# DLRM tower in raw Bass: one-hot matmul lookup for seven small tables, indirect gathers for the rest, pairwise products and a pipelined MLP tail over four phases

A Trainium2 kernel in raw Bass, reviewed for correctness before it was run.

## The reference

~~~python
import numpy as np
import jax
import jax.numpy as jnp
def _softmax(x, axis=-1):
    return jax.nn.softmax(x, axis=axis)
def _gelu(x):
    return jax.nn.gelu(x, approximate=True)
def _silu(x):
    return jax.nn.silu(x)
def _sigmoid(x):
    return jax.nn.sigmoid(x)
def _layernorm(x, axis=-1, eps=1e-05):
    m = jnp.mean(x, axis=axis, keepdims=True)
    v = jnp.var(x, axis=axis, keepdims=True)
    return (x - m) / jnp.sqrt(v + eps)
def _scatter_add(tgt, idx, src, axis=0):
    return tgt.at[idx].add(src)
def _segment_sum(src, seg, n):
    return jax.ops.segment_sum(src, seg, n)
kernel_name = 'mk_dlrm_tower_d1_rec_r8_b48892'
def setup_inputs(seed: int=0):
    np.random.seed(seed)
    _w = jnp.asarray
    def _rec_inputs():
        import jax
        import jax.numpy as jnp
        _tk = jax.random.key(seed)
        ids = jnp.stack([jax.random.randint(jax.random.fold_in(_tk, 200 + f), (2048,), 0, v, jnp.int32) for f, v in enumerate([1000, 1000, 12500, 1250, 12500, 1250, 125000, 1000, 1000, 1250, 1000, 1250, 1000, 1000, 1000, 1250, 1000, 1000, 12500, 12500, 1000, 12500, 1000, 12500, 1250, 12500])], axis=1)
        tbl_0 = 0.05 * jax.random.normal(jax.random.fold_in(_tk, 500 + 0), (1000, 128), jnp.float32)
        tbl_1 = 0.05 * jax.random.normal(jax.random.fold_in(_tk, 500 + 1), (1000, 128), jnp.float32)
        tbl_2 = 0.05 * jax.random.normal(jax.random.fold_in(_tk, 500 + 2), (12500, 128), jnp.float32)
        tbl_3 = 0.05 * jax.random.normal(jax.random.fold_in(_tk, 500 + 3), (1250, 128), jnp.float32)
        tbl_4 = 0.05 * jax.random.normal(jax.random.fold_in(_tk, 500 + 4), (12500, 128), jnp.float32)
        tbl_5 = 0.05 * jax.random.normal(jax.random.fold_in(_tk, 500 + 5), (1250, 128), jnp.float32)
        tbl_6 = 0.05 * jax.random.normal(jax.random.fold_in(_tk, 500 + 6), (125000, 128), jnp.float32)
        tbl_7 = 0.05 * jax.random.normal(jax.random.fold_in(_tk, 500 + 7), (1000, 128), jnp.float32)
        tbl_8 = 0.05 * jax.random.normal(jax.random.fold_in(_tk, 500 + 8), (1000, 128), jnp.float32)
        tbl_9 = 0.05 * jax.random.normal(jax.random.fold_in(_tk, 500 + 9), (1250, 128), jnp.float32)
        tbl_10 = 0.05 * jax.random.normal(jax.random.fold_in(_tk, 500 + 10), (1000, 128), jnp.float32)
        tbl_11 = 0.05 * jax.random.normal(jax.random.fold_in(_tk, 500 + 11), (1250, 128), jnp.float32)
        tbl_12 = 0.05 * jax.random.normal(jax.random.fold_in(_tk, 500 + 12), (1000, 128), jnp.float32)
        tbl_13 = 0.05 * jax.random.normal(jax.random.fold_in(_tk, 500 + 13), (1000, 128), jnp.float32)
        tbl_14 = 0.05 * jax.random.normal(jax.random.fold_in(_tk, 500 + 14), (1000, 128), jnp.float32)
        tbl_15 = 0.05 * jax.random.normal(jax.random.fold_in(_tk, 500 + 15), (1250, 128), jnp.float32)
        tbl_16 = 0.05 * jax.random.normal(jax.random.fold_in(_tk, 500 + 16), (1000, 128), jnp.float32)
        tbl_17 = 0.05 * jax.random.normal(jax.random.fold_in(_tk, 500 + 17), (1000, 128), jnp.float32)
        tbl_18 = 0.05 * jax.random.normal(jax.random.fold_in(_tk, 500 + 18), (12500, 128), jnp.float32)
        tbl_19 = 0.05 * jax.random.normal(jax.random.fold_in(_tk, 500 + 19), (12500, 128), jnp.float32)
        tbl_20 = 0.05 * jax.random.normal(jax.random.fold_in(_tk, 500 + 20), (1000, 128), jnp.float32)
        tbl_21 = 0.05 * jax.random.normal(jax.random.fold_in(_tk, 500 + 21), (12500, 128), jnp.float32)
        tbl_22 = 0.05 * jax.random.normal(jax.random.fold_in(_tk, 500 + 22), (1000, 128), jnp.float32)
        tbl_23 = 0.05 * jax.random.normal(jax.random.fold_in(_tk, 500 + 23), (12500, 128), jnp.float32)
        tbl_24 = 0.05 * jax.random.normal(jax.random.fold_in(_tk, 500 + 24), (1250, 128), jnp.float32)
        tbl_25 = 0.05 * jax.random.normal(jax.random.fold_in(_tk, 500 + 25), (12500, 128), jnp.float32)
        _rk = jax.random.fold_in(_tk, 7)
        r_dense_features = -0.000292821 + 1.00034 * jax.random.normal(jax.random.fold_in(_rk, 101), (2048, 128), jnp.float32)
        W_top1 = 0.0405887 * jax.random.normal(jax.random.fold_in(_tk, 801), (607, 512), jnp.float32)
        W_top2 = 0.0441942 * jax.random.normal(jax.random.fold_in(_tk, 802), (512, 256), jnp.float32)
        W_top3 = 0.0625 * jax.random.normal(jax.random.fold_in(_tk, 803), (256, 1), jnp.float32)
        b_top1 = jnp.zeros((512,), jnp.float32)
        b_top2 = jnp.zeros((256,), jnp.float32)
        return (r_dense_features, ids, tbl_0, tbl_1, tbl_2, tbl_3, tbl_4, tbl_5, tbl_6, tbl_7, tbl_8, tbl_9, tbl_10, tbl_11, tbl_12, tbl_13, tbl_14, tbl_15, tbl_16, tbl_17, tbl_18, tbl_19, tbl_20, tbl_21, tbl_22, tbl_23, tbl_24, tbl_25, W_top1, b_top1, W_top2, b_top2, W_top3)
    r_dense_features, ids, tbl_0, tbl_1, tbl_2, tbl_3, tbl_4, tbl_5, tbl_6, tbl_7, tbl_8, tbl_9, tbl_10, tbl_11, tbl_12, tbl_13, tbl_14, tbl_15, tbl_16, tbl_17, tbl_18, tbl_19, tbl_20, tbl_21, tbl_22, tbl_23, tbl_24, tbl_25, W_top1, b_top1, W_top2, b_top2, W_top3 = _rec_inputs()
    def _L0_rec_setup():
        import jax, jax.numpy as jnp
        import numpy as np
        F = 26
        _TRIU_I, _TRIU_J = np.triu_indices(F + 1, k=1)
        key = jax.random.key(seed)
        k1, k2 = jax.random.split(key)
        B, D = (4096, 128)
        dense_features = jax.random.normal(k1, (B, D), dtype=jnp.float32)
        sparse_features = jax.random.normal(k2, (B, F, D), dtype=jnp.float32)
        return {'dense_features': dense_features, 'sparse_features': sparse_features}
    _L0_rec_all = _L0_rec_setup()
    _L0_rec_in = {k: v for k, v in _L0_rec_all.items() if k in ()}
    del _L0_rec_all
    return {'r_dense_features': r_dense_features, 'ids': ids, 'tbl_0': tbl_0, 'tbl_1': tbl_1, 'tbl_2': tbl_2, 'tbl_3': tbl_3, 'tbl_4': tbl_4, 'tbl_5': tbl_5, 'tbl_6': tbl_6, 'tbl_7': tbl_7, 'tbl_8': tbl_8, 'tbl_9': tbl_9, 'tbl_10': tbl_10, 'tbl_11': tbl_11, 'tbl_12': tbl_12, 'tbl_13': tbl_13, 'tbl_14': tbl_14, 'tbl_15': tbl_15, 'tbl_16': tbl_16, 'tbl_17': tbl_17, 'tbl_18': tbl_18, 'tbl_19': tbl_19, 'tbl_20': tbl_20, 'tbl_21': tbl_21, 'tbl_22': tbl_22, 'tbl_23': tbl_23, 'tbl_24': tbl_24, 'tbl_25': tbl_25, 'W_top1': W_top1, 'b_top1': b_top1, 'W_top2': W_top2, 'b_top2': b_top2, 'W_top3': W_top3}
def reference(r_dense_features, ids, tbl_0, tbl_1, tbl_2, tbl_3, tbl_4, tbl_5, tbl_6, tbl_7, tbl_8, tbl_9, tbl_10, tbl_11, tbl_12, tbl_13, tbl_14, tbl_15, tbl_16, tbl_17, tbl_18, tbl_19, tbl_20, tbl_21, tbl_22, tbl_23, tbl_24, tbl_25, W_top1, b_top1, W_top2, b_top2, W_top3):
    import jax
    import jax.numpy as jnp
    def _L0_rec_ref(dense_features, sparse_features):
        import jax, jax.numpy as jnp
        import numpy as np
        F = 26
        _TRIU_I, _TRIU_J = np.triu_indices(F + 1, k=1)
        combined = jnp.concatenate([dense_features[:, None, :], sparse_features], axis=1)
        interactions = jnp.einsum('bfd,bgd->bfg', combined, combined)
        interactions_flat = interactions[:, _TRIU_I, _TRIU_J]
        return jnp.concatenate([dense_features, interactions_flat], axis=1)
    e = jnp.stack([tbl_0[ids[:, 0]], tbl_1[ids[:, 1]], tbl_2[ids[:, 2]], tbl_3[ids[:, 3]], tbl_4[ids[:, 4]], tbl_5[ids[:, 5]], tbl_6[ids[:, 6]], tbl_7[ids[:, 7]], tbl_8[ids[:, 8]], tbl_9[ids[:, 9]], tbl_10[ids[:, 10]], tbl_11[ids[:, 11]], tbl_12[ids[:, 12]], tbl_13[ids[:, 13]], tbl_14[ids[:, 14]], tbl_15[ids[:, 15]], tbl_16[ids[:, 16]], tbl_17[ids[:, 17]], tbl_18[ids[:, 18]], tbl_19[ids[:, 19]], tbl_20[ids[:, 20]], tbl_21[ids[:, 21]], tbl_22[ids[:, 22]], tbl_23[ids[:, 23]], tbl_24[ids[:, 24]], tbl_25[ids[:, 25]]], axis=1)
    z = _L0_rec_ref(r_dense_features, e)
    z = z.reshape(z.shape[0], -1)
    h = jnp.concatenate([z, r_dense_features], axis=1)
    h = jnp.maximum(h @ W_top1 + b_top1, 0.0)
    h = jnp.maximum(h @ W_top2 + b_top2, 0.0)
    y = h @ W_top3
    return y
_drawn_inputs = setup_inputs
def setup_inputs(seed=0):
    import zlib
    import numpy as np
    out = dict(_drawn_inputs(seed))
    spreads = {'b_top1': (0.0, 0.1), 'b_top2': (0.0, 0.1)}
    factors = {}
    for name, (base, spread) in spreads.items():
        noise = np.random.default_rng([zlib.crc32(name.encode()), seed]).standard_normal(out[name].shape)
        drawn = base * np.exp(spread * noise) if base else spread * noise
        out[name] = jnp.asarray(drawn.astype(out[name].dtype))
    for name, factor in factors.items():
        out[name] = (out[name] * factor).astype(out[name].dtype)
    return out
~~~

## The kernel

A first version; none has passed the check yet.

The kernel processes 2048 samples in four phases of 512. Seven 1000-row tables are held in SBUF as three bf16 parts and looked up by one-hot matmuls, while the other nineteen features arrive by indirect DMA. PE transposes put features on columns, matmuls over groups of four samples form all pairwise products, and transposes turn those into the first MLP layer's input. Each phase's MLP tail is interleaved with the next phase's lookups, and hand-counted semaphores order the five engines.

~~~python
from contextlib import ExitStack
import concourse.bass as bass
from concourse import mybir
F32 = mybir.dt.float32
F16 = mybir.dt.float16
BF16 = mybir.dt.bfloat16
I32 = mybir.dt.int32
ALU = mybir.AluOpType
ACT = mybir.ActivationFunctionType
P = 128
BATCH, D = 2048, 128
VOCAB = [1000, 1000, 12500, 1250, 12500, 1250, 125000, 1000, 1000, 1250, 1000, 1250, 1000,
         1000, 1000, 1250, 1000, 1000, 12500, 12500, 1000, 12500, 1000, 12500, 1250, 12500]
H1, H2 = 512, 256
SLOTS = len(VOCAB) + 1
COLS = SLOTS - 1
PAIRS = SLOTS * COLS // 2
PAIR_START = [c * COLS - c * (c - 1) // 2 for c in range(COLS)]
PICKED = [7, 8, 10, 12, 14, 16, 17]
NX = len(PICKED)
ROWS = 1000
VP, VQ = 125, ROWS // 125
assert all(VOCAB[f] == ROWS for f in PICKED)
PARTS = 3
BATCHES = [(0, 1), (4, 1), (10, 2), (19, 1), (23, 1)]
NB = len(BATCHES)
ARRIVING = [s + k * step for s, step in BATCHES for k in range(4)]
NG = len(ARRIVING) - 1
assert sorted(ARRIVING + [f + 1 for f in PICKED]) == list(range(SLOTS))
TILES = BATCH // P
TP = 4
PHASES = TILES // TP
NS = TP * P
GT = P // 4
GROUPS = TP * GT
PITCH = 32
KZ = PAIRS // 3
M1, M2 = H1 // P, H2 // P
U_Z, U_ZT, U_H1, U_H2, U_Y = 0, 7, 10, 14, 16
USES = 17
EMPTIED = ((USES + 1) // 2, USES // 2)
CHUNKS = [range(0, 4), range(4, 7), range(7, 10), range(10, 12), range(12, 14), range(14, 16),
          range(16, 17)]
assert len(CHUNKS) <= NX
def evens(k):
    return (k + 1) // 2
def odds(k):
    return k // 2
def dlrm_tower(nc, dense, ids, tables, w1_in, b1_in, w2_in, b2_in, w3_in, out):
    with ExitStack() as ctx:
        def sb(name, shape, dt):
            return ctx.enter_context(nc.sbuf_tensor(name, shape, dt))
        def psum(name, shape):
            return ctx.enter_context(nc.psum_tensor(name, shape, F32))
        def sem(name):
            return ctx.enter_context(nc.semaphore(name))
        ident = sb("ident", [P, P], F32)
        ident16 = sb("ident16", [P, P], F16)
        vocab_i = sb("vocab_i", [P, VQ], I32)
        vocab_f = sb("vocab_f", [P, VQ], F32)
        ids_all = sb("ids_all", [P, TILES, len(VOCAB)], I32)
        ids16 = sb("ids16", [P, NX, TILES], F16)
        ids_phase = sb("ids_phase", [P, NX, TP], F16)
        ids_tile = sb("ids_tile", [P, TP, len(VOCAB)], I32)
        arrived = sb("arrived", [P, TP, NB * 4, D], F32)
        cols = sb("cols", [P, TP, P, PITCH], F32)
        prod = sb("prod", [P, COLS, GROUPS], F32)
        pairs = sb("pairs", [P, 4, PAIRS], F32)
        pairs_t = sb("pairs_t", [P, 3, NS], F32)
        dense_t = sb("dense_t", [P, NS], F32)
        ids_wide = sb("ids_wide", [P, 2, NS], F16)
        onehot = sb("onehot", [P, 2, VQ, NS], BF16)
        table = sb("table", [P, NX, PARTS, VQ * D], BF16)
        w1 = sb("w1", [P, 4, M1, P], F32)
        w2 = sb("w2", [P, M1, M2, P], F32)
        w3 = sb("w3", [P, M2], F32)
        b1 = sb("b1", [P, M1], F32)
        b2 = sb("b2", [P, M2], F32)
        y_all = sb("y_all", [P, TILES], F32)
        spare = prod[:].rearrange("p c g -> p (c g)")
        h1 = spare[:, 0:M1 * NS].rearrange("p (m s) -> p m s", m=M1)
        h2 = spare[:, M1 * NS:(M1 + M2) * NS].rearrange("p (m s) -> p m s", m=M2)
        w1_raw = spare[:, 0:5 * H1].rearrange("p (k h) -> p k h", k=5)
        w2_raw = pairs_t[:].rearrange("p k s -> p (k s)")[:, 0:M1 * H2].rearrange("p (m h) -> p m h", m=M1)
        table_raw = arrived[:, TP - 1, 0:2 * VQ, :].rearrange("p (i q) d -> p i (q d)", i=2)
        rest = pairs[:].rearrange("p j k -> p (j k)")[:, 0:VQ * D]
        ps_ids = psum("ps_ids", [P, NS])
        ps_pick = psum("ps_pick", [P, NS])
        ps_tr = psum("ps_tr", [P, 2, 4 * P])
        ps_prod = psum("ps_prod", [P, 4, 4, P])
        s_raw = [sem("s_raw0"), sem("s_raw1")]
        s_hi = sem("s_hi")
        s_rest = sem("s_rest")
        s_mid = sem("s_mid")
        s_lo = sem("s_lo")
        s_ids = sem("s_ids")
        s_ids16 = sem("s_ids16")
        s_ident = sem("s_ident")
        s_ident0 = sem("s_ident0")
        s_const = sem("s_const")
        s_w_raw = sem("s_w_raw")
        s_w = sem("s_w")
        s_phase = sem("s_phase")
        s_idt = [sem(f"s_idt{t}") for t in range(TP)]
        s_dense = [sem(f"s_dense{t}") for t in range(TP)]
        s_rows = [sem(f"s_rows{t}") for t in range(TP)]
        s_wide_ps = sem("s_wide_ps")
        s_wide = sem("s_wide")
        s_onehot = sem("s_onehot")
        s_pick = sem("s_pick")
        s_picked = sem("s_picked")
        s_tr = sem("s_tr")
        s_cols = [sem("s_cols_v"), sem("s_cols_s")]
        s_prod_ps = sem("s_prod_ps")
        s_prod = [sem("s_prod_v"), sem("s_prod_s")]
        s_dense_t = sem("s_dense_t")
        s_tail_ps = sem("s_tail_ps")
        s_tail = [sem("s_tail_v"), sem("s_tail_s")]
        s_out = sem("s_out")
        ids_rows = ids.rearrange("(p t) f -> p t f", t=TILES)
        dense_rows = dense.rearrange("(p t) d -> p t d", t=TILES)
        def batch_columns(t, b):
            s0, step = BATCHES[b]
            return cols[:, t, :, s0:s0 + 3 * step + 1:step].rearrange("d p s -> d s p")
        def empty_batch(copy, t, b, done):
            k = t * NB + b
            copy(batch_columns(t, b), ps_tr[:, k % 2, :].rearrange("d (s p) -> d s p", s=4)).then_inc(done, 1)
        def empty_products(copy, t, h, done):
            b = 2 * (h % 2)
            g = t * GT + 8 * h
            for j in range(4):
                at = slice(32 * j, 32 * j + 32)
                for_j = ps_prod[at, b:b + 2, :, j * COLS:(j + 1) * COLS].rearrange("r b g c -> r (b g) c")
                last = copy(prod[at, :, g:g + 8].rearrange("r c g -> r g c"), for_j)
            last.then_inc(done, 1)
        def empty_pairs(copy, u, done):
            bank = ps_prod[:, u % 4].rearrange("g c (j r) -> g c j r", j=4)
            for c in range(4 * u, min(4 * u + 4, COLS)):
                start, n = PAIR_START[c], COLS - c
                last = copy(pairs[:, :, start:start + n], bank[:, c % 4, :, c + 1:SLOTS])
            last.then_inc(done, 1)
        def empty_pairs_t(copy, u, done):
            bank = ps_prod[0:KZ, u % 4]
            copy(pairs_t[0:KZ, u - U_ZT, :].rearrange("k (g j) -> k j g", j=4), bank).then_inc(done, 1)
        block = ctx.enter_context(nc.Block())
        @block.sync
        def _(sp):
            sp.dma_start(ids_all[:], ids_rows).then_inc(s_ids, 16)
            def load_tile(n, t, first):
                if not first:
                    sp.wait_ge(s_rows[t], 16 * NG * n)
                sp.dma_start(ids_tile[:, t, :], ids_rows[:, n * TP + t, :]).then_inc(s_idt[t], 16)
                if not first:
                    sp.wait_ge(s_tr, (n - 1) * TP * NB + (t + 1) * NB)
                elif t == TP - 1:
                    sp.wait_ge(s_lo, NX)
                sp.dma_start(arrived[:, t, 0, :], dense_rows[:, n * TP + t, :]).then_inc(s_dense[t], 16)
            load_tile(0, 0, True)
            for i in range(NX):
                if i >= 2:
                    sp.wait_ge(s_rest, i - 1)
                sp.dma_start(table_raw[0:VP, i % 2, :],
                             tables[PICKED[i]].rearrange("(p q) d -> p (q d)", q=VQ)).then_inc(s_raw[i % 2], 16)
                if i < TP - 2:
                    load_tile(0, i + 1, True)
                if i == 3:
                    sp.dma_start(w1_raw[:, 0, :], w1_in[0:D, :]).then_inc(s_w_raw, 16)
                    sp.dma_start(w1_raw[:, 1, :], w1_in[D + PAIRS:, :]).then_inc(s_w_raw, 16)
                    sp.dma_start(w1_raw[0:KZ, 2:5, :],
                                 w1_in[D:D + PAIRS, :].rearrange("(k p) h -> p k h", p=KZ)).then_inc(s_w_raw, 16)
                    sp.dma_start(w2_raw, w2_in.rearrange("(p m) h -> p m h", m=M1)).then_inc(s_w_raw, 16)
                    sp.dma_start(w3[:], w3_in.rearrange("(p m) o -> p (m o)", m=M2)).then_inc(s_w_raw, 16)
                    sp.dma_start(b1[:], b1_in.rearrange("(p m) -> p m", m=M1)).then_inc(s_w_raw, 16)
                    sp.dma_start(b2[:], b2_in.rearrange("(p m) -> p m", m=M2)).then_inc(s_w_raw, 16)
            load_tile(0, TP - 1, True)
            with sp.Fori(1, PHASES) as n:
                for t in range(TP):
                    load_tile(n, t, False)
            sp.wait_ge(s_tail[0], PHASES * EMPTIED[0])
            sp.dma_start(out.rearrange("(p t) o -> p (t o)", t=TILES), y_all[:]).then_inc(s_out, 16)
            sp.wait_ge(s_out, 16)
        @block.gpsimd
        def _(pool):
            nc.gpsimd.memset(ident[:], 0.0).then_inc(s_ident0, 1)
            pool.wait_ge(s_ident0, 1)
            nc.gpsimd.affine_select(out=ident[:], in_=ident[:], compare_op=ALU.not_equal, fill=1.0, base=0,
                                    pattern=[[-1, P]], channel_multiplier=1).then_inc(s_ident, 1)
            nc.gpsimd.iota(vocab_i[:], pattern=[[1, VQ]], base=0, channel_multiplier=VQ).then_inc(s_ident, 1)
            def gather_tile(n, t, first):
                pool.wait_ge(s_idt[t], 16 * (n + 1))
                if first and t == TP - 1:
                    pool.wait_ge(s_lo, NX)
                if not first:
                    pool.wait_ge(s_tr, (n - 1) * TP * NB + (t + 1) * NB)
                for k in range(1, NG + 1):
                    f = ARRIVING[k] - 1
                    pool.indirect_dma_start(arrived[:, t, k, :], None, tables[f],
                                            bass.IndirectOffsetOnAxis(ids_tile[:, t, f:f + 1], 0)
                                            ).then_inc(s_rows[t], 16)
            for t in range(TP):
                gather_tile(0, t, True)
            with pool.Fori(1, PHASES) as n:
                for t in range(TP):
                    gather_tile(n, t, False)
        @block.tensor
        def _(pe):
            def spread_ids(n, i, first):
                if i == 0:
                    pe.wait_ge(s_phase, n + 1)
                if not (first and i == 0):
                    pe.wait_ge(s_wide, n * NX + i)
                for t in range(TP):
                    last = nc.tensor.matmul(ps_ids[:, t * P:(t + 1) * P],
                                            ids_phase[:, i, t:t + 1].to_broadcast([P, P]), ident16[:],
                                            start=True, stop=True)
                last.then_inc(s_wide_ps, 1)
            def pick_rows(n, i, first):
                pe.wait_ge(s_onehot, (n * NX + i + 1) * VQ)
                if not (first and i == 0):
                    pe.wait_ge(s_picked, n * NX + i)
                if first:
                    pe.wait_ge(s_lo, i + 1)
                for q in range(VQ):
                    for part in range(PARTS):
                        last = nc.tensor.matmul(ps_pick[:], table[0:VP, i, part, q * D:(q + 1) * D],
                                                onehot[0:VP, i % 2, q, :],
                                                start=(q == 0 and part == 0), stop=(q == VQ - 1 and part == PARTS - 1))
                last.then_inc(s_pick, 1)
            def transpose_tile(n, t):
                pe.wait_ge(s_rows[t], 16 * NG * (n + 1))
                pe.wait_ge(s_dense[t], 16 * (n + 1))
                for b in range(NB):
                    k = t * NB + b
                    if not (isinstance(n, int) and n == 0 and k < 2):
                        pe.wait_ge(s_cols[k % 2], n * (TP * NB // 2) + k // 2)
                    for s in range(4):
                        last = nc.tensor.transpose(ps_tr[:, k % 2, s * P:(s + 1) * P],
                                                   arrived[:, t, 4 * b + s, :], ident[:])
                    last.then_inc(s_tr, 1)
            def multiply_tile(n, t, first):
                pe.wait_ge(s_cols[0], n * (TP * NB // 2) + evens((t + 1) * NB))
                pe.wait_ge(s_cols[1], n * (TP * NB // 2) + odds((t + 1) * NB))
                if t == 0:
                    pe.wait_ge(s_picked, (n + 1) * NX)
                    if not first:
                        pe.wait_ge(s_tail[0], n * EMPTIED[0])
                        pe.wait_ge(s_tail[1], n * EMPTIED[1])
                for h in range(4):
                    if not (first and t == 0 and h < 2):
                        pe.wait_ge(s_prod[h % 2], (n * TP + t) * 2 + h // 2)
                    for g in range(8):
                        s = 4 * (8 * h + g)
                        dst = ps_prod[:, 2 * (h % 2) + g // 4, g % 4, 0:4 * COLS]
                        last = nc.tensor.matmul(dst, cols[:, t, s:s + 4, :].rearrange("d p s -> d (p s)"),
                                                cols[:, t, s:s + 4, 0:COLS],
                                                start=True, stop=True)
                    last.then_inc(s_prod_ps, 1)
            def tail(n, chunk, first):
                for u in CHUNKS[chunk]:
                    e, even, odd = u % 4, n * EMPTIED[0], n * EMPTIED[1]
                    if u >= 4:
                        pe.wait_ge(s_tail[u % 2], (odd if u % 2 else even) + u // 2 - 1)
                    if u == U_Z:
                        pe.wait_ge(s_prod[0], (n + 1) * TP * 2)
                        pe.wait_ge(s_prod[1], (n + 1) * TP * 2)
                    if u in (U_ZT, U_H1, U_H2, U_Y):
                        pe.wait_ge(s_tail[0], even + evens(u))
                        pe.wait_ge(s_tail[1], odd + odds(u))
                    if u == U_H1:
                        pe.wait_ge(s_dense_t, n + 1)
                        if first:
                            pe.wait_ge(s_w, 9)
                    if u < U_ZT:
                        for c in range(4 * u, min(4 * u + 4, COLS)):
                            last = nc.tensor.transpose(ps_prod[:, e, c % 4, :], prod[:, c, :], ident[:])
                    elif u < U_H1:
                        k = u - U_ZT
                        for j in range(4):
                            last = nc.tensor.transpose(ps_prod[0:KZ, e, j, :], pairs[:, j, k * KZ:(k + 1) * KZ],
                                                       ident[:])
                    elif u < U_H2:
                        m = u - U_H1
                        dst = ps_prod[:, e].rearrange("p g c -> p (g c)")
                        nc.tensor.matmul(dst, w1[:, 0, m, :], dense_t[:], start=True, stop=False)
                        for k in range(3):
                            last = nc.tensor.matmul(dst, w1[0:KZ, k + 1, m, :], pairs_t[0:KZ, k, :],
                                                    start=False, stop=(k == 2))
                    elif u < U_Y:
                        m = u - U_H2
                        dst = ps_prod[:, e].rearrange("p g c -> p (g c)")
                        for k in range(M1):
                            last = nc.tensor.matmul(dst, w2[:, k, m, :], h1[:, k, :],
                                                    start=(k == 0), stop=(k == M1 - 1))
                    else:
                        for t in range(TP):
                            for k in range(M2):
                                last = nc.tensor.matmul(ps_prod[:, e, 0, t:t + 1], h2[:, k, t * P:(t + 1) * P],
                                                        w3[:, k:k + 1], start=(k == 0), stop=(k == M2 - 1))
                    last.then_inc(s_tail_ps, 1)
            def phase(n, first):
                spread_ids(n, 0, first)
                for i in range(NX):
                    if i + 1 < NX:
                        spread_ids(n, i + 1, first)
                    if not first and i < len(CHUNKS):
                        tail(n - 1, i, False)
                    pick_rows(n, i, first)
                transpose_tile(n, 0)
                for t in range(TP):
                    if t + 1 < TP:
                        transpose_tile(n, t + 1)
                    multiply_tile(n, t, first)
            pe.wait_ge(s_const, 2)
            phase(0, True)
            pe.wait_ge(s_w, 9)
            with pe.Fori(1, PHASES) as n:
                phase(n, False)
            for chunk in range(len(CHUNKS)):
                tail(PHASES - 1, chunk, False)
        @block.vector
        def _(dve):
            copy = nc.vector.tensor_copy
            def one_hot(n, i, first):
                for q in range(VQ):
                    if q == 0:
                        dve.wait_ge(s_wide, n * NX + i + 1)
                        if not (first and i < 2):
                            dve.wait_ge(s_pick, n * NX + i - 1)
                    nc.vector.tensor_scalar(onehot[0:VP, i % 2, q, :], ids_wide[0:VP, i % 2, :],
                                            vocab_f[0:VP, q:q + 1], None, ALU.is_equal).then_inc(s_onehot, 1)
            def split_table(i):
                raw = table_raw[0:VP, i % 2, :]
                dve.wait_ge(s_hi, i + 1)
                if i:
                    dve.wait_ge(s_mid, i)
                    dve.wait_ge(s_lo, i)
                nc.vector.tensor_tensor(rest[0:VP], raw, table[0:VP, i, 0, :], ALU.subtract).then_inc(s_rest, 1)
                dve.wait_ge(s_mid, i + 1)
                dve.wait_ge(s_rest, i + 1)
                nc.vector.tensor_tensor(table[0:VP, i, 2, :], rest[0:VP], table[0:VP, i, 1, :],
                                        ALU.subtract).then_inc(s_lo, 1)
            def lay_out_weights():
                dve.wait_ge(s_w_raw, 16 * 7)
                nc.vector.tensor_tensor(w1[:, 0, :, :].rearrange("p m j -> p j m"),
                                        w1_raw[:, 0, :].rearrange("p (j m) -> p j m", m=M1),
                                        w1_raw[:, 1, :].rearrange("p (j m) -> p j m", m=M1), ALU.add).then_inc(s_w, 1)
                for k in range(3):
                    nc.vector.tensor_copy(w1[0:KZ, k + 1, :, :].rearrange("p m j -> p j m"),
                                          w1_raw[0:KZ, k + 2, :].rearrange("p (j m) -> p j m", m=M1)).then_inc(s_w, 1)
                for k in range(M1):
                    nc.vector.tensor_copy(w2[:, k, :, :].rearrange("p m j -> p j m"),
                                          w2_raw[:, k, :].rearrange("p (j m) -> p j m", m=M2)).then_inc(s_w, 1)
                dve.wait_ge(s_lo, NX)
                nc.vector.memset(cols[:, :, :, SLOTS:PITCH], 0.0).then_inc(s_w, 1)
            def empty_tile(n, t):
                for b in range(NB):
                    if (t * NB + b) % 2 == 0:
                        dve.wait_ge(s_tr, n * TP * NB + t * NB + b + 1)
                        empty_batch(copy, t, b, s_cols[0])
            def empty_tail(n, chunk):
                for u in CHUNKS[chunk]:
                    if u % 2:
                        continue
                    dve.wait_ge(s_tail_ps, n * USES + u + 1)
                    bank = ps_prod[:, u % 4].rearrange("p g c -> p (g c)")
                    if u < U_ZT:
                        empty_pairs(copy, u, s_tail[0])
                    elif u < U_H1:
                        empty_pairs_t(copy, u, s_tail[0])
                    elif u < U_H2:
                        m = u - U_H1
                        nc.vector.tensor_scalar(h1[:, m, :], bank, b1[:, m:m + 1], 0.0, ALU.add,
                                                ALU.max).then_inc(s_tail[0], 1)
                    elif u < U_Y:
                        m = u - U_H2
                        nc.vector.tensor_scalar(h2[:, m, :], bank, b2[:, m:m + 1], 0.0, ALU.add,
                                                ALU.max).then_inc(s_tail[0], 1)
                    else:
                        copy(y_all[:, bass.ds(n * TP, TP)], bank[:, 0:TP]).then_inc(s_tail[0], 1)
            def phase(n, first):
                if not first:
                    dve.wait_ge(s_wide_ps, n * NX)
                copy(ids_phase[:], ids16[:, :, bass.ds(n * TP, TP)]).then_inc(s_phase, 1)
                if first:
                    split_table(0)
                one_hot(n, 0, first)
                for i in range(NX):
                    if first and i + 1 < NX:
                        split_table(i + 1)
                    if not first and i < len(CHUNKS):
                        empty_tail(n - 1, i)
                    if i + 1 < NX:
                        one_hot(n, i + 1, first)
                if first:
                    lay_out_weights()
                empty_tile(n, 0)
                for t in range(TP):
                    if t + 1 < TP:
                        empty_tile(n, t + 1)
                    for h in (0, 2):
                        dve.wait_ge(s_prod_ps, n * TP * 4 + 4 * t + h + 1)
                        empty_products(copy, t, h, s_prod[0])
            dve.wait_ge(s_ident, 2)
            copy(ident16[:], ident[:]).then_inc(s_const, 1)
            copy(vocab_f[:], vocab_i[:]).then_inc(s_const, 1)
            dve.wait_ge(s_ids, 16)
            for i, f in enumerate(PICKED):
                copy(ids16[:, i, :], ids_all[:, :, f]).then_inc(s_ids16, 1)
            dve.wait_ge(s_ids16, NX)
            dve.wait_ge(s_const, 2)
            phase(0, True)
            with dve.Fori(1, PHASES) as n:
                phase(n, False)
            for chunk in range(len(CHUNKS)):
                empty_tail(PHASES - 1, chunk)
        @block.scalar
        def _(act):
            copy = nc.scalar.copy
            def widen(n, i, first):
                act.wait_ge(s_wide_ps, n * NX + i + 1)
                if not (first and i < 2):
                    act.wait_ge(s_onehot, (n * NX + i - 1) * VQ)
                copy(ids_wide[:, i % 2, :], ps_ids[:]).then_inc(s_wide, 1)
            def split_table(i):
                act.wait_ge(s_raw[i % 2], 16 * (i // 2 + 1))
                copy(table[0:VP, i, 0, :], table_raw[0:VP, i % 2, :]).then_inc(s_hi, 1)
                act.wait_ge(s_rest, i + 1)
                copy(table[0:VP, i, 1, :], rest[0:VP]).then_inc(s_mid, 1)
            def empty_tile(n, t):
                for b in range(NB):
                    if (t * NB + b) % 2:
                        act.wait_ge(s_tr, n * TP * NB + t * NB + b + 1)
                        empty_batch(copy, t, b, s_cols[1])
            def empty_tail(n, chunk):
                for u in CHUNKS[chunk]:
                    if u % 2 == 0:
                        continue
                    act.wait_ge(s_tail_ps, n * USES + u + 1)
                    bank = ps_prod[:, u % 4].rearrange("p g c -> p (g c)")
                    if u < U_ZT:
                        empty_pairs(copy, u, s_tail[1])
                    elif u < U_H1:
                        empty_pairs_t(copy, u, s_tail[1])
                    elif u < U_H2:
                        m = u - U_H1
                        nc.scalar.activation(h1[:, m, :], bank, ACT.Relu, bias=b1[:, m:m + 1]).then_inc(s_tail[1], 1)
                    else:
                        m = u - U_H2
                        nc.scalar.activation(h2[:, m, :], bank, ACT.Relu, bias=b2[:, m:m + 1]).then_inc(s_tail[1], 1)
            def phase(n, first):
                if first:
                    split_table(0)
                widen(n, 0, first)
                for i in range(NX):
                    if first and i + 1 < NX:
                        split_table(i + 1)
                    if i + 1 < NX:
                        widen(n, i + 1, first)
                    if not first and i < len(CHUNKS):
                        empty_tail(n - 1, i)
                    act.wait_ge(s_pick, n * NX + i + 1)
                    copy(cols[:, :, :, PICKED[i] + 1], ps_pick[:].rearrange("d (t p) -> d t p", t=TP)
                         ).then_inc(s_picked, 1)
                if first:
                    act.wait_ge(s_w, 9)
                empty_tile(n, 0)
                for t in range(TP):
                    if t + 1 < TP:
                        empty_tile(n, t + 1)
                    for h in (1, 3):
                        act.wait_ge(s_prod_ps, n * TP * 4 + 4 * t + h + 1)
                        empty_products(copy, t, h, s_prod[1])
                act.wait_ge(s_cols[0], (n + 1) * (TP * NB // 2))
                copy(dense_t[:].rearrange("d (t p) -> d t p", t=TP), cols[:, :, :, 0]).then_inc(s_dense_t, 1)
            phase(0, True)
            with act.Fori(1, PHASES) as n:
                phase(n, False)
            for chunk in range(len(CHUNKS)):
                empty_tail(PHASES - 1, chunk)
def kernel(**inputs):
    import numpy as _np
    import concourse.bacc as _bacc
    from concourse import mybir as _mybir
    from concourse.bass_utils import run_bass_kernel_spmd as _run
    nc = _bacc.Bacc("TRN2", target_bir_lowering=False, num_devices=1)
    arrays, args = {}, {}
    names = ["r_dense_features", "ids"] + [f"tbl_{f}" for f in range(len(VOCAB))]
    for name in names + ["W_top1", "b_top1", "W_top2", "b_top2", "W_top3"]:
        a = _np.ascontiguousarray(inputs[name])
        arrays[f"in_{name}_dram"] = a
        args[name] = nc.dram_tensor(f"in_{name}_dram", a.shape, _mybir.dt.from_np(a.dtype), kind="ExternalInput").ap()
    out = nc.dram_tensor("out_0_dram", (BATCH, 1), F32, kind="ExternalOutput").ap()
    dlrm_tower(nc, args["r_dense_features"], args["ids"], [args[f"tbl_{f}"] for f in range(len(VOCAB))],
               args["W_top1"], args["b_top1"], args["W_top2"], args["b_top2"], args["W_top3"], out)
    r = _run(nc, [arrays], core_ids=[0])
    return r.results[0]["out_0_dram"]
~~~

## The check

The check is the build for the chip, then a run in the instruction-level simulator with its race detector on. The run must end, and the outputs must be finite and agree with the reference within bounds. The ways it can end:

A. it passes
B. a data race: two accesses to the same memory (SBUF, PSUM or DRAM) that nothing orders, a PSUM bank conflict among them
C. a semaphore race: a wait that different increments can meet, or an increment or clear that is not ordered with a wait and can change what the wait sees
D. deadlock or hang: instructions wait on each other for ever, whether the build finds the cycle, the simulator stops, or the run times out
E. NaN or inf turns up in an output or on the way
F. wrong values: finite, but they differ from the reference by more than the check allows
G. a read of memory that was never written or still holds another tile's data, or an access out of bounds
H. the build refuses the kernel: no space, an operand or instruction that the hardware rules do not allow, or a check of the builder such as low-precision accumulation
I. the chip stops the program with an error

## The review, before the run

**Space.** The SBUF tensors sum to about 210,632 bytes per partition. The largest are `cols` 65,536, `table` 43,008, `arrived` 40,960, `onehot` 16,384 and `prod` 13,312. The Trainium skill's SBUF page leaves about 208 KiB, or 212,992 bytes, so they fit with roughly 2.3 KB spare. PSUM takes 1+1+2+4 = 8 banks, exactly full.

**Double buffers with odd NX.** `onehot` and `ids_wide` are indexed by `i % 2`, but NX is 7, so i=6 and the next phase's i=0 share buffer 0.
- `one_hot(n, 0)` waits only for `s_pick >= 7n - 1`, which does not cover pick 6 of the previous phase.
- The vector engine has already waited on `s_prod_ps` in that phase. PE reaches those products only after all seven picks, so the write is ordered.
- `widen(n, 0)` waits for `(7n - 1) * 8` one-hots. ACT earlier waited for `s_pick >= 7n`, and that pick needed `s_onehot >= 56n`. This is safe too.

**Aliases.**
- `table_raw` lies in `arrived[:, 3]`. Both the dense load and the gathers of tile 3 wait for `s_lo >= NX`. Reuse of a half waits for `s_rest >= i - 1`, which follows `s_hi`.
- `rest` lies in `pairs`. The next split waits for `s_mid` and `s_lo`.
- `w1_raw` lies in `prod` and `w2_raw` in `pairs_t`. ACT waits for `s_w >= 9` (1+3+4+1), and the vector engine's own product copies wait for `s_prod_ps`, which PE raises behind its wait on `s_cols[0]`.
- `h1` and `h2` lie in `prod`. They are written after tail use 10 or later, and PE read `prod` in uses 0 to 6. The next `empty_products` follows `s_prod_ps`, which comes after use 16.

**PSUM banks.**
- `ps_tr`: twenty batches per phase is even, so parity holds. The wait `n*10 + k//2` covers batch k-2.
- `ps_prod` products: even h uses banks 0 and 1 (vector), odd h uses banks 2 and 3 (ACT). The wait is `(4n+t)*2 + h//2`.
- `ps_prod` tail: use u waits for `u//2 - 1` more same-parity drains, which is exactly use u-4. Uses 0 to 3 are covered by the `s_prod` wait at `U_Z`. The next multiply waits for 9n and 8n drains.
- `ps_ids` and `ps_pick` are guarded by `s_wide` and `s_picked`.
- Every accumulation group closes before another starts in its bank. The skill's PSUM page says a starting matmul clears bits and not data, so the packed transposes and the four y columns survive.

**DMA semaphores.** `s_rows[t]` is waited on only at the full 16·19·(n+1). `s_w_raw` is waited on at 112. `s_raw`, `s_idt[t]` and `s_dense[t]` each have one transfer in flight.

**Same-engine reads after writes.** `rest`, `ids16`, `vocab_f` and `ident` all have waits. `dense_t` reads ACT's own columns of tiles 1 and 3. PE's multiply waited for `s_cols[1]`, and ACT then waited for `s_prod_ps`, so this is closed.

**Deadlock.** Phase 0 walks through: split, widen, one-hot and pick advance in step on all engines. In later phases each chunk is drained by both engines before the next chunk needs it. The order transpose(t+1), multiply(t) matches the order of the drains.

**Layout.** Pairs start at `26c - c(c-1)/2`. The sample index `g*4 + j` in `pairs_t` matches `(t p)` in `dense_t`. The unit order `j*4 + m` agrees among W1, b1 and W2's rows, and `j*2 + m` agrees among W2's columns, b2 and w3. Both dense blocks of W1 are summed.

**Uninitialised data.** Slots 27 to 31 of `cols` are zeroed before the vector engine's first `s_cols` increment. Each product copy writes full 32-row blocks, so the later transposes see no NaN.

**Numerics.** Ids below 1000 are exact in fp16. The hi, mid and lo bf16 parts restore about 24 bits. The rest is fp32.

**Least trust.** The vector engine and ACT write interleaved strided columns of `cols`, `prod` and `pairs` at the same time. The bytes are disjoint, but only an element-exact detector agrees. Next come builder details: the runtime index `ids_rows[:, n * TP + t, :]`, and the three-dimensional moving operand `cols[:, t, s:s + 4, 0:COLS]` against a flat 104-column output.

Chances: A 0.64, B 0.09, C 0.02, D 0.04, E 0.01, F 0.05, G 0.02, H 0.12, I 0.01.

Forecast: A

## The result

The version passed the check.

## Why

The pass is the only run shown. What follows is read from the code. No variant with a part left out was run, so every slip named below is not run.

**Buffers with parity `i % 2` over seven lookups.** Lookups 6 and 0 of neighbouring phases share buffer 0. For i = 0, `dve.wait_ge(s_pick, n * NX + i - 1)` asks for 7n - 1, one short of the last reader of that buffer.

Program order closes the gap. The vector engine has already passed `dve.wait_ge(s_prod_ps, n * TP * 4 + 4 * t + h + 1)` for the previous phase, and PE issues those products after all seven `pick_rows`. A second chain closes it too: `dve.wait_ge(s_wide, n * NX + i + 1)` needs `widen(n, 0)`, which ACT runs after its own wait for pick 7n. `ids_wide` is closed in the same way, by ACT's `act.wait_ge(s_pick, n * NX + i + 1)`.

**`ps_tr`.** `k = t * NB + b` runs over 4·5 = 20 batches per phase. `k` starts again at 0 in each phase, so the vector engine always drains bank 0 and ACT bank 1. The count is even, so each adds 10 per phase, which is the `n * (TP * NB // 2)` in the waits. An odd number of batches per phase would give the vector engine one drain more than ACT, and the same term would fall short for bank 0.

**`ps_prod` in two roles.** For products, h = 0 and 2 use banks 0 and 1, and h = 1 and 3 use banks 2 and 3. `pe.wait_ge(s_prod[h % 2], (n * TP + t) * 2 + h // 2)` counts the earlier drains of the same pair.

In the tail, use u takes bank u % 4, and `u // 2 - 1` means that use u - 4 is drained. The handovers are `(n + 1) * TP * 2` at `U_Z` and `n * EMPTIED[0]`, `n * EMPTIED[1]` at t = 0. `EMPTIED` is (9, 8). Writing 8 for both would leave the wait at t = 0 short of use 16, the y columns in bank 0. What order remained there would rest on `s_cols[0]`, which the vector engine raises for the new phase after that copy.

**Aliases.** `table_raw` lies in `arrived[:, TP - 1]`; the tile's dense load and its gathers both wait for `s_lo` to reach `NX`. `w1_raw` and `h1`/`h2` lie in `prod`. ACT's `act.wait_ge(s_w, 9)` keeps its first product copies behind the weight layout, and 9 is 1 + 3 + 4 + 1. Without that line the order would rest on `s_cols[0]`, which the vector engine first raises after the layout and on which PE's first products wait, and so on that engine finishing its work in order.

**Refills across phases.** Gathers and dense loads wait for `s_tr` at `(n - 1) * TP * NB + (t + 1) * NB`, so PE has finished with the old tile. `ids_tile` waits for all 19 gathers of its tile. `cols` is rewritten only after transposes or picks that PE issues behind the previous phase's products. Slot 0 also has a reader on ACT, the copy into `dense_t`; `pe.wait_ge(s_dense_t, n + 1)` at `U_H1` puts that copy before the next phase's transposes.

**`dense_t`.** Slot 0 belongs to batches k = 0, 5, 10 and 15, so tiles 1 and 3 are ACT's own writes. Of the slot 0 writes, `s_cols[0]` counts only those of tiles 0 and 2. ACT's own part is ordered through PE's wait on `s_cols[1]` and ACT's later wait on `s_prod_ps`.

**Progress.** The uses that wait for all earlier drains are 7, 10, 14 and 16, and each starts a chunk. Both draining engines work through the chunks in PE's order, so no such wait needs a drain that lies behind its own chunk.

**Numbers.** Ids below 1000 survive fp16. Three bf16 parts rebuild each table value in fp32 PSUM. `"k (g j) -> k j g"` puts a sample at 4g + j, which matches `"d (t p)"`.

The pass does not give the size of the numeric error. Nor does it show which chain of waits the race detector used where the direct wait is one short.

## On a chip

The pass says nothing about speed, nor about whether the chip's fp32 matmuls and transposes keep the simulator's precision; nothing shown settles either. The Trainium skill's VectorE page reports stale same-engine reads on trn2 when no semaphore stands between writer and reader. In this code the reads of `rest`, `ids16`, `vocab_f` and, for the copy into `dense_t`, slot 0 of `cols` are each covered by a wait or a chain of waits, but no chip run is shown.

## The review in hindsight

The forecast was right. The deciding step was the odd `NX`: the review saw that `one_hot(n, 0)` waits only for `s_pick >= 7n - 1`, did not call it a race on sight, and found the ordering in "PE reaches those products only after all seven picks". It treated `widen(n, 0)` and ACT's own part of `dense_t` with the same care. Its SBUF sum of 210,632 bytes also holds when added up again.

There were real gaps. The refill of `arrived` and `ids_tile` in later phases, and the overwriting of `cols`, `ids_phase` and `dense_t` from one phase to the next, were never traced. The `s_tr`, `s_rows`, `s_wide_ps` and `s_dense_t` waits that guard them were available to quote. The deadlock paragraph asserted that the engines "advance in step" without setting each engine's order side by side. Those places were sound, but the review did not show it.

The place it trusted least, two engines writing interleaved columns of one tensor, caused no report in this run.

## What to carry to other kernels

When a two-slot buffer is used an odd number of times per loop trip, compute the wait for the first use of the next trip with real numbers. If it is one short, look for an ordering through another engine, and note that moving code can remove it. When one PSUM bank set or SBUF tensor serves two roles, check both handovers, into the second role and back, with the full count of each draining engine. A wait on a group of DMAs sharing one semaphore is sure at the full total when no later DMA on that semaphore can start before the wait has passed.
